# A change to a kernel

A Trainium2 kernel in raw Bass. Each change is traced through the code before it is run; then its result is given, and at the end why.

## The inputs

From the reference program:

~~~python
kernel_name = 'mk_seq_postln_d1_jaxref_r4_906d6c'
~~~

The reference program's inputs, by name, type and shape:

~~~text
L0_attn_x: float32 [8, 512, 256]
L0_attn_W_in: float32 [256, 768]
L0_attn_b_in: float32 [768]
L0_attn_short_w: float32 [768, 3]
L0_attn_short_b: float32 [768]
L0_attn_W1: float32 [3, 64]
L0_attn_b1: float32 [64]
L0_attn_f1: float32 [64]
L0_attn_W2: float32 [64, 64]
L0_attn_b2: float32 [64]
L0_attn_f2: float32 [64]
L0_attn_W3: float32 [64, 256]
L0_attn_b3: float32 [256]
L0_attn_filter_bias: float32 [256]
L0_attn_W_out: float32 [256, 256]
L0_attn_b_out: float32 [256]
L0_ffn_gate_w: float32 [16, 256]
L0_ffn_w1: float32 [16, 128, 256]
L0_ffn_w3: float32 [16, 128, 256]
L0_ffn_w2: float32 [16, 256, 128]
L0_ffn_sw1: float32 [128, 256]
L0_ffn_sw3: float32 [128, 256]
L0_ffn_sw2: float32 [256, 128]
~~~

## The kernel

This version passes the check below. Parts that the changes do not touch are left out, as marked.

~~~python
from contextlib import ExitStack
import numpy as np
import concourse.bass as bass
from concourse import mybir
F32 = mybir.dt.float32
F32R = mybir.dt.float32r
I32 = mybir.dt.int32
U32 = mybir.dt.uint32
ALU = mybir.AluOpType
ACT = mybir.ActivationFunctionType
AXX = mybir.AxisListType.X
P = 128
B, L, D = 8, 512, 256
TT = L // P
DC = D // P
UC = 3 * DC
NF = L // 2 // P
HF = 64
E, TOPK, HID = 16, 4, 128
PARTS = TOPK + 1
NTOK = B * L
ROW = D + 2
UNROLL = 8
# ... lines 24 to 30 stand in the diff
NTILE = most_tiles(B)
# ... lines 32 to 40 stand in the diff
NROWS = E * REGION + SPARE * P
SEG = NCLASS * E
W13, W2 = E * DC * 2 * HID, E * D
NPART = 4
PART = W13 // NPART
LOW = 1024
GROUPS = (range(7), range(7, 13), range(13, TT * TOPK))
END_GROUPS = ((range(5), range(5, 10), range(10, TT * TOPK)), (range(7), range(7, 12), range(12, TT * TOPK)))
NPAD = (E + SPARE) * P
EPS = 1e-5
ROUND = 1.5 * 2.0 ** 23
PI2_HI, PI2_MID, PI2_LO = 6.28125, 0.0019350051879882812, 3.019916050561733e-07
PI_MAX = 3.1415925
def shape_constants():
    n = np.concatenate([np.arange(0, L, 2), np.arange(1, L, 2)])
    ang = np.pi * np.outer(n, 2 * np.arange(L // 2) + 1) / (2 * L)
    fwd = np.concatenate([np.cos(ang), -np.sin(ang)], 1)
    inv = np.concatenate([np.cos(ang.T), -np.sin(ang.T)], 0) / L
    t = np.arange(L, dtype=np.float32) / np.float32(L - 1)
    a = np.float32(2.0 * np.pi) * np.arange(L, dtype=np.float32) / np.float32(L)
    ph = np.float32(0.0001) * a
    pe = np.stack([t, np.cos(ph), -np.sin(ph)], 0).astype(np.float32)
    dmax, dmin = np.log(0.01) / 0.3, np.log(0.01) / 1.5
    deltas = np.abs(np.linspace(dmax, dmin, D).astype(np.float32))
    decay = np.exp(-t[:, None] * deltas[None, :]).astype(np.float32)
    p = np.arange(P)
    tri = (p[:, None] < p[None, :]).astype(np.float32)
    dest = (P * np.arange(TT)[None, :, None] + p[:, None, None]) * PARTS + np.arange(TOPK)[None, None, :]
    pad = np.zeros((NPAD, ROW), np.int32)
    pad[:, ROW - 1] = NTOK * PARTS + np.arange(NPAD)
    pos = np.stack([p, GTILE[0] + p], 1)
    step = np.where(np.arange(SEG) % E == E - 1, 1 - E, 1)
    step[-1] = 0
    tile_at = np.concatenate([pos, P * pos, np.tile(step, (P, 1))], 1)
    return {
        "c_fwd": fwd.astype(np.float32),
        "c_inv": inv.astype(np.float32),
        "c_pe": np.ascontiguousarray(pe[:, ::-1]),
        "c_decay": np.ascontiguousarray(decay[::-1][n]),
        "c_ident": np.eye(P, dtype=np.float32),
        "c_tri": tri,
        "c_eidx": np.tile(np.arange(E, dtype=np.float32), (P, 1)),
        "c_base": np.tile(REGION * np.arange(E, dtype=np.float32), (P, 1)),
        "c_dest": dest.reshape(P, TT * TOPK).astype(np.int32),
# ... lines 85 to 87 left out
def after(eng, sem, value):
    if not isinstance(value, int) or value > 0:
# ... lines 90 to 94 left out
def build(nc, io, out):
    ctx = ExitStack()
    with ctx:
# ... lines 98 to 117 left out
        dest = sb("dest", [P, TT * TOPK], I32)
# ... lines 119 to 135 left out
        row = sb("row", [P, TT, TOPK, ROW])
# ... lines 137 to 144 left out
        onehot = sb("onehot", [P, TT, TOPK, E])
        maskp = sb("maskp", [P, 2 * TT + 1, E])
        base = sb("base", [P, E])
        slot_e = sb("slot_e", [P, TT, E])
        slot_f = sb("slot_f", [P, TT * TOPK])
        slot = [sb(f"slot{q}", [P, TT * TOPK], U32) for q in range(2)]
# ... lines 151 to 162 left out
        cuts = sb("cuts", [P, NCLASS, E])
        edge = sb("edge", [P, NCLASS + 1, E])
# ... lines 165 to 173 left out
        tab_e = sb("tab_e", [1, 2 * AT_Y + NTILE + 2 * UNROLL], I32)
# ... lines 175 to 205 left out
        ty = sb("ty", [P, UNROLL, D])
# ... lines 207 to 212 left out
        row_last = sb("row_last", [P, TT, TOPK, ROW])
# ... lines 214 to 218 left out
        yb_end = [w13_hi[:, t * TOPK * D:(t + 1) * TOPK * D].bitcast(F32) for t in range(TT)]
# ... lines 220 to 240 left out
        scattered = sem("scattered")
        stored = [sem(f"stored{q}") for q in range(2)]
        cut_made, tabled, pad_made, padded, tab_made, tab_ready = (
            sem(n) for n in ("cut_made", "tabled", "pad_made", "padded", "tab_made", "tab_ready"))
# ... lines 245 to 250 left out
        res_out = [sem(f"res_out{u}") for u in range(UNROLL)]
# ... lines 252 to 258 left out
        TAB_AT = ((0, 3, 7, 11), (17, 21, 25, 29))
        ZEROED = 8 + UC
        BATCH_ROWS = 16 * TT * TOPK
# ... lines 262 to 264 left out
        SPREAD = E // UNROLL
        LAST_B = TURN_B + 1
        END_B = B - 1
        ACC_STORED = (B // 2, B // 2 - 1)
        END_HALF = TT // 2
        block = ctx.enter_context(nc.Block())
        def batches(eng, body, first=3, end=B - 1):
            for i in range(first):
                body(i, i % 2, i // 2)
            with eng.Fori((first + 1) // 2, (end + 1) // 2) as h:
                body(2 * h - 1, 1, h - 1)
                body(2 * h, 0, h)
            for i in range(end, B + 1):
                body(i, i % 2, i // 2)
        def in_tail(b):
            return isinstance(b, int) and b >= LAST_B
        def is_last(b):
            return isinstance(b, int) and b == END_B
        def on_pe(b, t):
            return in_tail(b) and t % 2 == 1
        def pe_sums(b, t):
            return 2 * (b - LAST_B) + (t + 1) // 2
        def dve_adds(b, t):
            if in_tail(b):
                return 12 * LAST_B + 6 * (b - LAST_B) + 3 * (t // 2)
            return 12 * b + 3 * t
        def is0(i):
            return isinstance(i, int) and i == 0
        def is1(i):
            return isinstance(i, int) and i == 1
        def has_next(i):
            return not (isinstance(i, int) and i >= B - 1)
        def two_next(i):
            return not (isinstance(i, int) and i >= B - 2)
        def is_end(i):
            return isinstance(i, int) and i == B - 1
        def has_this(i):
            return not (isinstance(i, int) and i == B)
        def x1_bank(i, c):
            return c if is_end(i) else 6 + c
        def zT_bank(i):
            return 4 if is0(i) else 6
# ... lines 307 to 317 stand in the diff
                    between(g)
            with eng.Fori(first // 2, (NSUM if last else NTURN) // 2) as h:
# ... lines 320 to 326 stand in the diff
                for u in range(2 * j, min(2 * j + 2, UNROLL)):
                    last(TURN_B, TURN_B % 2, TURN_B // 2, u)
            for u in range(UNROLL):
                last(LAST_B, LAST_B % 2, LAST_B // 2, u)
            end()
        def back(g, j, q, h, d):
            n = (d - j + PAIRS - 1) // PAIRS
            if n > 0:
                g, j, q, h = g - n, j - d + n * PAIRS, (q - n) % 2, h + (q - n) // 2 if (q - n) // 2 else h
            else:
                j = j - d
            if isinstance(g, int) and not 0 <= g < NTURN:
                return None
            return g, j, q, h, g * PAIRS + j
        @block.sync
        def _(sp):
            for dst, name in ((pe, "c_pe"), (fw1, "W1"), (fpar[:, :], "fpar")):
                sp.dma_start(dst, io[name]).then_inc(ld_net, 16)
            sp.dma_start(xT[:, :, :], io["xT"][0].rearrange("(c p) t -> p c t", p=P)).then_inc(ld_xT, 16)
            sp.dma_start(fw2, io["W2"]).then_inc(ld_net2, 16)
            sp.dma_start(fw3, io["W3b"]).then_inc(ld_decay, 16)
            sp.dma_start(ident[:, :], io["c_ident"]).then_inc(ld_ident, 16)
            sp.wait_ge(ld_xT, 16)
            sp.wait_ge(ld_win, 16)
            sp.dma_start(decay[:, :, :], io["c_decay"].rearrange("(t p) d -> p t d", p=P)).then_inc(ld_decay, 16)
            sp.dma_start(fwd[:, :, :], io["c_fwd"].rearrange("(t p) f -> p t f", p=P)).then_inc(ld_fwd, 16)
            sp.dma_start(inv[:, :, :], io["c_inv"].rearrange("(f p) t -> p f t", p=P)).then_inc(ld_inv, 16)
            sp.dma_start(xtok[:, :, :], io["x"][0].rearrange("(t p) d -> p t d", p=P)).then_inc(ld_xtok, 16)
            sp.dma_start(w_out[:, :, :], io["W_out"].rearrange("(c p) n -> p c n", p=P)).then_inc(ld_out, 16)
            sp.dma_start(bout[:, :], io["b_out"].partition_broadcast(P)).then_inc(ld_out, 16)
            sp.dma_start(gate[:, :, :], io["gate"].rearrange("(c p) n -> p c n", p=P)).then_inc(ld_ffn, 16)
            sp.dma_start(sw13[:, :, :], io["sw13"].rearrange("(c p) n -> p c n", p=P)).then_inc(ld_ffn, 16)
            sp.dma_start(sw2[:, :], io["sw2"]).then_inc(ld_ffn, 16)
            sp.dma_start(base[:, :], io["c_base"]).then_inc(ld_route, 16)
            for dst, name in ((tri, "c_tri"), (eidx, "c_eidx"), (base0, "c_base"), (dest, "c_dest"), (tile_at, "c_tile")):
                sp.dma_start(dst[:, :], io[name]).then_inc(ld_route, 16)
            def load_xT(i):
                sp.wait_ge(pe_u, UC * i)
                sp.dma_start(xT[:, :, :], io["xT"][i].rearrange("(c p) t -> p c t", p=P)).then_inc(ld_xT, 16)
            def table_row(g):
                sp.wait_ge(tab_made, g + 1)
                for n, (tab, at) in enumerate(((tab_row, 0), (tab_e, 2 * AT_Y))):
                    at += g * GTILE[0]
                    sp.dma_start(tab[0:1, at:at + GTILE[g]], tab_col[g][0:GTILE[g], n:n + 1]).then_inc(tab_ready, 16)
            def pad(e, at):
                sp.dma_start(rows_d[bass.ds(at, P), :].bitcast(I32), io["c_pad"][e * P:(e + 1) * P, :]).then_inc(padded, 16)
            def body(i, q, h):
                if two_next(i):
                    load_xT(i + 2)
                if isinstance(i, int) and i == 2:
                    sp.dma_start(rows_d[E * REGION:, :].bitcast(I32), io["c_pad"][E * P:, :]).then_inc(ld_dump, 16)
                if isinstance(i, int) and i == LAST_B + 1:
                    sp.wait_ge(dve_conv, 2 * VC * B)
                    sp.wait_ge(pool_conv, 2 * DC * B)
                    sp.wait_ge(pe_u, UC * B)
                    k = E // NPART
                    for n in range(NPART):
                        sp.dma_start(w13_lo[:, n * PART:(n + 1) * PART].bitcast(F32).rearrange("p (e c n) -> p e c n", e=k, c=DC),
                                     io["w13"][n * k:(n + 1) * k].rearrange("e (c p) n -> p e c n", p=P)).then_inc(ld_w13[n], 16)
                    sp.wait_ge(pe_fwd, 2 * NF * B)
                    sp.wait_ge(dve_Y, 2 * NF * B)
                    sp.dma_start(w2_lo[:, :].bitcast(F32).rearrange("p (e d) -> p e d", e=E),
                                 io["w2"].rearrange("e h d -> h e d")).then_inc(ld_w2, 16)
                    table_row(0)
                if has_next(i):
                    sp.wait_ge(dve_r, 2 * (i + 1))
                    sp.dma_start(xtok[:, :, :], io["x"][i + 1].rearrange("(t p) d -> p t d", p=P)
                                 ).then_inc(ld_xtok, 16)
            load_xT(1)
            batches(sp, body, 3, B - 3)
            sp.wait_ge(ld_dump, 16)
            sp.wait_ge(scattered, BATCH_ROWS * CUTS[0])
            sp.wait_ge(tab_ready, 32)
            sp.wait_ge(dve_r, 2 * B)
            first_row, pad_at, calls = [], [], []
            def turn(g, j, q, h):
# ... lines 403 to 411 stand in the diff
                after(sp, t_yc, 2 * (g * PAIRS + j + 1) - RING)
                for u in (2 * j, 2 * j + 1):
                    sp.dma_start(xt[:, q * UNROLL + u, :], rows_d[bass.ds(first_row[u], P), :]).then_inc(ld_xt[q * UNROLL + u], 16)
            def pads():
                sp.wait_ge(pad_made, 1)
                for half in range(SPREAD):
                    at = load_several(sp, pad_row[0:1, half * UNROLL:(half + 1) * UNROLL], UNROLL, f"pad{half}", NROWS - P)
# ... lines 419 to 438 stand in the diff
                if b:
                    sp.wait_ge(ln_bn, TT * (B + b - 1) + t + 1)
                at = (b * L + t * P) * PARTS
                sp.dma_start(yb[t], parts_d[at:at + P * PARTS, :].rearrange("(p k) d -> p (k d)", k=PARTS)).then_inc(ld_last[t], 16)
            def end():
                for n in range(UNROLL):
                    sp.wait_ge(res_out[n], 16 * NTURN)
                for t in range(TT):
                    at = (END_B * L + t * P) * PARTS
                    sp.dma_start(yb_end[t].rearrange("p (k d) -> p k d", k=TOPK),
                                 parts_d[at:at + P * PARTS, :].rearrange("(p k) d -> p k d", k=PARTS)[:, 0:TOPK, :]
                                 ).then_inc(end_ld[t], 16)
                sp.wait_ge(f_ob, 1)
# ... lines 452 to 458 stand in the diff
        @block.gpsimd
        def _(pool):
            def round_x(i):
                after(pool, pe_u, UC * i)
                pool.dma_start(xT_hi[:, :, :], io["xT"][i].rearrange("(c p) t -> p c t", p=P)).then_inc(ld_xhi, 16)
            def rest_x(i):
                pool.wait_ge(ld_xT, 16 * (i + 1))
                pool.wait_ge(ld_xhi, 16 * i)
                nc.gpsimd.tensor_tensor(out=xT_lo[:, :, :], in0=xT[:, :, :], in1=xT_hi[:, :, :].bitcast(F32),
                                        op=ALU.subtract).then_inc(pool_xlo, 1)
            def add_bias(i):
                pool.wait_ge(ld_xtok, 16 * (i + 1))
                nc.gpsimd.tensor_tensor(out=xtok[:, :, :], in0=xtok[:, :, :],
                                        in1=bout[:, :].unsqueeze(1).broadcast_to([P, TT, D]),
                                        op=ALU.add).then_inc(pool_xb, 1)
            def add_tap(i, q, c):
                pool.wait_ge(act_tap, 2 * DC * i + DC + c + 1)
                nc.gpsimd.tensor_tensor(out=x0[q][:, c, :], in0=x0[q][:, c, :], in1=prodA[:, c, :], op=ALU.add).then_inc(pool_conv, 1)
            def add_newest(i, q, c):
                pool.wait_ge(pool_conv, 2 * (DC * i + c) + 1)
                nc.gpsimd.tensor_tensor(out=x0[q][:, c, :], in0=x0[q][:, c, :], in1=up[VC + c][:, 2:], op=ALU.add).then_inc(pool_conv, 1)
            round_x(1)
            pool.wait_ge(dve_z, DC)
            for c in range(DC):
                add_tap(0, 0, c)
                add_newest(0, 0, c)
            rest_x(1)
            pool.wait_ge(ld_out, 32)
            add_bias(0)
            def body(i, q, h):
                if is0(i):
                    pool.dma_start(w13_hi[:, :].rearrange("p (e c n) -> p e c n", e=E, c=DC),
                                   io["w13"].rearrange("e (c p) n -> p e c n", p=P)).then_inc(ld_moe, 16)
                    pool.dma_start(w2_hi[:, :].rearrange("p (e d) -> p e d", e=E),
                                   io["w2"].rearrange("e h d -> h e d")).then_inc(ld_moe, 16)
                third = not (is0(i) or is1(i))
                if third:
                    pool.wait_ge(pe_x1T, DC * i)
                    scatters(i - 2, q, groups_of(i - 2)[1])
                if not has_this(i):
# ... lines 499 to 504 left out
                if not is0(i) and has_this(i):
# ... lines 506 to 508 left out
                if third and has_this(i):
# ... lines 510 to 518 left out
                if not is0(i):
                    pool.wait_ge(dve_slot, SLOT_N * i)
                    pool.wait_ge(dve_row, 3 * i)
                    if not (isinstance(i, int) and i >= B - 1):
# ... lines 523 to 525 left out
            def groups_of(b):
                return END_GROUPS[b - B + 2] if isinstance(b, int) and b >= B - 2 else GROUPS
            def scatters(b, q, group):
                for n in group:
                    if isinstance(b, int) and b >= B - 2 and n % TOPK == 0:
                        pool.wait_ge(act_row, TT * b + n // TOPK + 1)
                    scatter(n, q, row_of(b))
            def scatter(n, q, src):
                pool.indirect_dma_start(
                    out=rows_d, out_offset=bass.IndirectOffsetOnAxis(ap=slot[q][:, n:n + 1], axis=0),
                    in_=src[:, n // TOPK, n % TOPK, :], in_offset=None).then_inc(scattered, 16)
            batches(pool, body, 3, B - 3)
# ... lines 538 to 540 left out
            def behind(k, pairs):
                return min(k + pairs + 1, NTURN * PAIRS) if isinstance(k, int) else k + pairs + 1
            def turn(g, j, q, h):
                pair = back(g, j, q, h, AT_Y)
                if pair:
# ... lines 546 to 550 left out
                    for u in (2 * v, 2 * v + 1):
# ... lines 552 to 554 left out
                        pool.indirect_dma_start(
                            out=parts_d,
                            out_offset=bass.IndirectOffsetOnAxis(ap=goes[:, q_ * UNROLL + u:q_ * UNROLL + u + 1].bitcast(U32), axis=0),
                            in_=ty[:, u, :], in_offset=None
                        ).then_inc(res_out[u], 16)
            def last(b, q, h, u):
                if 0 < b <= TURN_B and u == 0:
                    pool.wait_ge(ln_var, B + b)
                    pool.wait_ge(act_x1, TT * (B + b - 1))
                    nc.gpsimd.tensor_tensor(out=rstd[:, :], in0=var[:, :], in1=mhalf[:, :], op=ALU.pow).then_inc(f_root, 1)
            def end():
                pass
            tiles(pool, turn, 2, None, last, end)
        @block.tensor
        def _(pe_e):
# ... lines 570 to 654 left out
            def body(i, q, h):
                if has_this(i):
# ... lines 657 to 664 left out
                if not is0(i):
                    transpose_x1(i, q)
                    if is_end(i):
                        gates(i)
                if has_this(i):
# ... lines 670 to 681 left out
                if is_end(i):
# ... lines 683 to 685 left out
                elif not has_this(i):
# ... lines 687 to 695 left out
                if has_this(i) and not is_end(i):
# ... lines 697 to 700 left out
            def transpose_x1(i, q):
                pe_e.wait_ge(act_x1, TT * i)
                if is_end(i):
                    pe_e.wait_ge(dve_acc, 2 * (i - 1))
                elif has_this(i):
# ... lines 706 to 747 left out
            batches(pe_e, body)
# ... lines 749 to 751 left out
            def products(parts, x, ps, first, last):
# ... lines 753 to 755 left out
                return te_.matmul(ps, x_lo, w_hi, start=False, stop=last)
            expert, calls = [], []
            def load_experts(g):
                calls.append(g)
                n = 2 * (PAIRS - AT_H + AT_Y)
                expert[:] = load_several(pe_e, tab_e[0:1, bass.ds(g * UNROLL, n)], n, f"expert{len(calls)}", E - 1)
            def turn(g, j, q, h):
# ... lines 763 to 765 left out
                if pair:
                    _, v, _, _, k = pair
                    if isinstance(k, int) and k == 0:
# ... lines 769 to 774 left out
                if pair:
                    _, v, _, _, k = pair
                    if isinstance(k, int) and k == 0:
# ... lines 778 to 788 left out
                    if isinstance(k, int) and k == 0:
                        shared_out(B, 6)
                pair = back(g, j, q, h, 0)
                if pair:
                    for a in range(2):
                        at = q * UNROLL + 2 * j + a
# ... lines 795 to 800 left out
                if pair:
                    _, v, _, _, k = pair
                    if isinstance(k, int) and k == 0:
# ... lines 804 to 813 left out
            def sum_one(b, t):
# ... lines 815 to 821 left out
                if is_last(b):
                    part = [yb_end[t][:, k * D:(k + 1) * D] for k in range(TOPK)] + [acc[:, t, :]]
# ... lines 824 to 826 left out
            def last(b, q, h, u):
                if in_tail(b) and u % 2 == 0 and on_pe(b, u // 2):
                    sum_one(b, u // 2)
            def end():
                sum_one(END_B, 1)
                sum_one(END_B, 3)
            tiles(pe_e, turn, 4, second_table, last, end)
        @block.scalar
        def _(act):
# ... lines 836 to 883 left out
            def store_acc(i, q):
                act.wait_ge(dve_acc, 2 * (i + 1))
                sc.dma_start(parts_d[bass.ds(i * L * PARTS, L * PARTS), :].rearrange("(t p k) d -> p t k d", p=P, k=PARTS)[:, :, TOPK, :],
# ... lines 887 to 901 left out
            def body(i, q, h):
                if has_this(i):
# ... lines 904 to 910 left out
                if not has_this(i):
                    fill_rows(i - 2, q, range(2))
                if has_this(i):
                    copy_even(i, 1, pe_fwd, act_even)
                if has_this(i) and not (is0(i) or is1(i)):
# ... lines 916 to 922 left out
                if not has_this(i):
# ... lines 924 to 930 left out
                if not has_this(i):
                    fill_rows(i - 2, q, range(3, TT))
                    fill_rows(i - 1, 1 - q)
                if not is0(i) and not is_end(i):
                    silu(i - 1)
                if not has_this(i):
# ... lines 937 to 939 left out
                if has_this(i):
# ... lines 941 to 948 left out
            def fill_rows(i, q, ts=range(TT)):
                if row_of(i) is row:
                    after(act, scattered, BATCH_ROWS * i)
                for t in ts:
                    sc.copy(row_of(i)[:, t, :, 0:D], x1[q][:, t:t + 1, :].broadcast_to([P, TOPK, D])).then_inc(act_row, 1)
            batches(act, body)
            def turn(g, j, q, h):
# ... lines 956 to 972 left out
                if pair:
                    g_, v, q_, _, k = pair
                    act.wait_ge(t_y, k + 1)
                    for u in (2 * v, 2 * v + 1):
                        after(act, res_out[u], 16 * g_)
                    at = q_ * UNROLL + 2 * v
                    sc.copy(goes[:, at:at + 2], xt[:, at:at + 2, D + 1].bitcast(I32)).then_inc(t_goes, 1)
                    for n, u in enumerate((2 * v, 2 * v + 1)):
                        sc.activation(ty[:, u, :], bank[6 + v % 2][:, n * D:(n + 1) * D], ACT.Identity,
                                      scale=xt[:, q_ * UNROLL + u, D:D + 1]).then_inc(t_yc, 1)
# ... lines 983 to 995 left out
            def last(b, q, h, u):
                t = u // 2
                if b > TURN_B and u == 0:
                    drain_root(b - 1)
                if in_tail(b) and u % 2 and on_pe(b, t):
                    copy_sum(b, q, t)
                if b:
                    if u in (5, 6):
                        finish(b - 1, 1 - q, h if q else h - 1, u - 5)
                    if u == 7:
                        store(b - 1, 1 - q)
# ... lines 1007 to 1013 left out
            def end():
# ... lines 1015 to 1034 left out
            tiles(act, turn, 2, None, last, end)
        @block.vector
        def _(dve):
# ... lines 1038 to 1042 left out
            ve.memset(cuts[:, :, :], 0.0).then_inc(zeroed, 1)
# ... lines 1044 to 1132 left out
                    dve.wait_ge(pool_conv, 2 * DC * (i + 1))
                def split(ap):
                    return ap.rearrange("p s (h d) -> p s h d", d=D)
                ve.tensor_tensor(prodA[:, :, :], V[:, :, :], spec[:, f, :, :], ALU.mult).then_inc(dve_mul, 1)
                ve.tensor_tensor(split(prodB[:, :, :]), split(V[:, :, :]), split(spec[:, f, :, :])[:, :, ::-1, :],
                                 ALU.mult).then_inc(dve_mul, 1)
                dve.wait_ge(dve_mul, n + 2)
                ve.tensor_tensor(V[:, :, 0:D], prodA[:, :, 0:D], prodA[:, :, D:], ALU.subtract).then_inc(dve_prod, 1)
                ve.tensor_tensor(V[:, :, D:], prodB[:, :, 0:D], prodB[:, :, D:], ALU.add).then_inc(dve_prod, 1)
                dve.wait_ge(dve_prod, n + 2)
                if f == 0:
                    after(dve, pe_y, DC * i)
                ve.tensor_tensor(Y[:, f, 0, :], V[:, 0, :], V[:, 1, :], ALU.add).then_inc(dve_Y, 1)
                ve.tensor_tensor(Y[:, f, 1, :], V[:, 0, :], V[:, 1, :], ALU.subtract).then_inc(dve_Y, 1)
            def body(i, q, h):
                if has_this(i):
                    for f in range(NF):
                        product(i, f)
                        if is_end(i) and f == 0:
                            logits(i)
                if has_next(i):
                    for n in range(VC):
                        conv(i + 1, n)
                    make_z(i + 1)
                if is_end(i):
                    top(i)
                if has_this(i):
                    after(dve, pe_o, 2 * i)
                    for c in range(DC):
                        dve.wait_ge(pe_y, DC * i + c + 1)
                        dve.wait_ge(pool_conv, 2 * DC * (i + 1))
                        ve.scalar_tensor_tensor(yx[:, c, :].rearrange("p (m s) -> p m s", s=2),
                                                bank[4 + c][:, :].rearrange("p (s m) -> p m s", s=2), f_bias[:, c:c + 1],
                                                x0[q][:, c, :].rearrange("p (m s) -> p m s", s=2),
                                                ALU.add, ALU.mult).then_inc(dve_y, 1)
                if is_end(i):
                    slots(i, q, h, 6)
                    residual(i)
                    norm_scales(i)
                    dve.wait_ge(ld_moe, 32)
# ... lines 1173 to 1179 stand in the diff
                    low13(2)
                    gated(i - 1)
                    logits(i, 4)
                    low13(3)
                    top(i)
                    add_shared(i - 1, 1 - q, h - 1 if q == 0 else h)
                    for n in range(4, 6):
                        low13(n)
                    slots(i, q, h, 5)
                    dve.wait_ge(dve_slot, SLOT_N * (i - 1) + 2)
                    ve.tensor_copy(pad_row[:, :], base[0:1, :]).then_inc(pad_made, 1)
                    end_rows(i - 1)
                    for n in range(6, W13 // LOW):
                        low13(n)
                    for n in range(W2 // LOW):
                        low2(n)
                    return
                if not is0(i):
                    logits(i)
                    top(i)
                    gated(i)
                residual(i)
                if not is0(i):
                    add_shared(i, q, h)
                norm_scales(i)
                if not is0(i):
                    slots(i, q, h, 6)
                    end_rows(i - 1)
            def low13(n):
                if n % (PART // LOW) == 0:
                    dve.wait_ge(ld_w13[n // (PART // LOW)], 16)
                at = slice(n * LOW, (n + 1) * LOW)
                ve.tensor_tensor(w13_lo[:, at], w13_lo[:, at].bitcast(F32), w13_hi[:, at].bitcast(F32),
                                 ALU.subtract).then_inc(lo_made, 1)
            def low2(n):
                if n == 0:
                    dve.wait_ge(ld_w2, 16)
                at = slice(n * LOW, (n + 1) * LOW)
                ve.tensor_tensor(w2_lo[:, at], w2_lo[:, at].bitcast(F32), w2_hi[:, at].bitcast(F32),
                                 ALU.subtract).then_inc(lo_made, 1)
            def logits(i, at=0):
# ... lines 1221 to 1224 left out
                ve.tensor_tensor(lg[:, :, :], lgt, lmax[:, :].unsqueeze(2).broadcast_to([P, TT, E]),
                                 ALU.subtract).then_inc(dve_lg, 1)
            def top(i):
                n0 = TOP_N * (i - 1)
                dve.wait_ge(act_exp, i)
                dve.sem_inc(dve_seen, 1)
                for t in range(TT):
                    ve.max(m8[:, t, :], ex[:, t, :]).then_inc(dve_top, 1)
                dve.wait_ge(dve_top, n0 + TT)
                ve.tensor_reduce(out=den[:, :], in_=m8[:, :, 0:TOPK], axis=AXX, op=ALU.add).then_inc(dve_top, 1)
                for t in range(TT):
                    ve.max_index(i8[:, t, :], m8[:, t, :], ex[:, t, :]).then_inc(dve_top, 1)
                dve.wait_ge(dve_top, n0 + 2 * TT + 1)
                ve.reciprocal(rden[:, :], den[:, :]).then_inc(dve_top, 1)
                ve.tensor_tensor(onehot[:, :, :, :],
                                 eidx[:, :].unsqueeze(1).unsqueeze(1).broadcast_to([P, TT, TOPK, E]),
                                 i8[:, :, 0:TOPK].unsqueeze(3).broadcast_to([P, TT, TOPK, E]),
                                 ALU.is_equal).then_inc(dve_top, 1)
                dve.wait_ge(dve_top, n0 + 2 * TT + 3)
                after(dve, pe_rank, i - 1)
                ve.tensor_reduce(out=maskp[:, TT:2 * TT, :], in_=onehot[:, :, :, :].rearrange("p t k e -> p t e k"),
                                 axis=AXX, op=ALU.add).then_inc(dve_top, 1)
            def gated(i):
                dve.wait_ge(act_silu, i)
                ve.tensor_tensor(aT[:, :], bank[3][:, :], aT[:, :], ALU.mult).then_inc(dve_aT, 1)
            def add_shared(i, q, h, at=0):
                after(dve, stored[q], 16 * h)
                for a in range(2):
                    dve.wait_ge(pe_sh, 2 * (i - 1) + a + 1)
                    ve.tensor_tensor(acc[:, 2 * a:2 * a + 2, :], bank[at + a][:, :].rearrange("p (t d) -> p t d", d=D),
                                     x1[1 - q][:, 2 * a:2 * a + 2, :], ALU.add).then_inc(dve_acc, 1)
            def slots(i, q, h, at):
                n0 = SLOT_N * (i - 1)
                rank = bank[at][:, 0:(TT + 1) * E].rearrange("p (t e) -> p t e", e=E)
                dve.wait_ge(pe_rank, i)
                ve.tensor_tensor(slot_e[:, :, :], rank[:, 0:TT, :], base[:, :].unsqueeze(1).broadcast_to([P, TT, E]),
                                 ALU.add).then_inc(dve_slot, 1)
                dve.wait_ge(dve_slot, n0 + 1)
                ve.tensor_tensor(base[:, :], base[:, :], rank[:, TT, :], ALU.add).then_inc(dve_slot, 1)
                ve.tensor_tensor(onehot[:, :, :, :], onehot[:, :, :, :],
                                 slot_e[:, :, :].unsqueeze(2).broadcast_to([P, TT, TOPK, E]), ALU.mult).then_inc(dve_slot, 1)
                dve.wait_ge(dve_slot, n0 + 3)
                ve.tensor_reduce(out=slot_f[:, :], in_=onehot[:, :, :, :].rearrange("p t k e -> p (t k) e"),
# ... lines 1268 to 1282 stand in the diff
                for a in range(2):
                    dve.wait_ge(pe_o, 2 * i + a + 1)
                    ve.tensor_tensor(r[:, 2 * a:2 * a + 2, :].rearrange("p t d -> p (t d)"), bank[4 + a][:, :],
                                     xtok[:, 2 * a:2 * a + 2, :].rearrange("p t d -> p (t d)"), ALU.add).then_inc(dve_r, 1)
                dve.wait_ge(dve_r, 2 * (i + 1))
                for t in range(TT):
                    norm_stats(r, t)
                norm_var(i)
            def end_rows(i):
                if row_of(i) is row:
                    after(dve, scattered, BATCH_ROWS * i)
                ve.tensor_tensor(row_of(i)[:, :, :, D], m8[:, :, 0:TOPK], rden[:, :].unsqueeze(2).broadcast_to([P, TT, TOPK]),
                                 ALU.mult).then_inc(dve_row, 1)
                ve.tensor_copy(row_of(i)[:, :, :, D + 1].bitcast(I32), dest[:, :].rearrange("p (t k) -> p t k", k=TOPK)
                               ).then_inc(dve_row, 1)
                dve.wait_ge(dve_row, 3 * i + 2)
                ve.tensor_scalar(dest[:, :], dest[:, :], L * PARTS, None, ALU.add).then_inc(dve_row, 1)
            def table(g, parts=range(4)):
                for part in parts:
                    steps = [TAB_AT[g][part]]
                    def step(ins):
                        steps[0] += 1
                        ins.then_inc(tabled, 1)
                        dve.wait_ge(tabled, steps[0])
                    if part == 0:
                        if g:
                            step(ve.tensor_copy(cuts[:, NCLASS - 1, :], base[:, :]))
                        step(ve.tensor_tensor(cnt[:, 0, :], cuts[:, 0, :], base0[:, :], ALU.subtract))
                        step(ve.scalar_tensor_tensor(cnt[:, 1:, :], cuts[:, 1:, :], float(P - 1),
                                                     base0[:, :].unsqueeze(1).broadcast_to([P, NCLASS - 1, E]),
                                                     ALU.add, ALU.subtract))
                        step(ve.tensor_copy(cnt_i, cnt))
                    if part == 1:
                        step(ve.tensor_scalar(cnt_i, cnt_i, P.bit_length() - 1, None, ALU.arith_shift_right))
                        step(ve.tensor_copy(edge[:, 1:, :], cnt_i))
                        step(ve.tensor_tensor(cnt, edge[:, 1:, :], edge[:, 0:NCLASS, :], ALU.subtract))
                        step(ve.tensor_tensor_scan(cend, ones[:, 0:SEG], cnt.rearrange("p k e -> p (k e)"), 0.0, ALU.mult, ALU.add))
                    if part == 2:
                        step(ve.tensor_tensor(cnt, edge[:, 1:, :], cend.rearrange("p (k e) -> p k e", e=E), ALU.subtract))
                        step(ve.scalar_tensor_tensor(cnt, cnt, float(P), base0[:, :].unsqueeze(1).broadcast_to([P, NCLASS, E]),
                                                     ALU.mult, ALU.add))
                        val, mv = cnt.rearrange("p k e -> p (k e)"), move
                        step(ve.tensor_tensor(mv[:, 0:SEG - 1], val[:, 1:SEG], val[:, 0:SEG - 1], ALU.subtract))
                        step(ve.tensor_scalar(mv[:, SEG - 1:SEG], edge[:, NCLASS, E - 1:E], float(-P), float(REGION), ALU.mult, ALU.add))
                    if part == 3:
                        step(ve.tensor_scalar(past[:, 0, :], cend, tile_at[:, g:g + 1], None, ALU.is_le))
                        step(ve.tensor_tensor(past[:, 1, :], past[:, 0, :], tile_at[:, 4:4 + SEG], ALU.mult))
                        step(ve.tensor_tensor(past[:, 0, :], past[:, 0, :], move, ALU.mult))
                        step(ve.tensor_reduce(out=tab_f, in_=past, axis=AXX, op=ALU.add))
# ... lines 1332 to 1338 stand in the diff
                pair = back(g, j, q, h, AT_A)
                if pair:
                    _, v, _, _, k = pair
                    dve.wait_ge(t_ahi, k + 1)
                    ve.tensor_tensor(taT_lo[:, v % 2, :, :].rearrange("p a t -> p (a t)"), bank[4 + v % 2][:, 0:2 * P],
                                     taT_hi[:, v % 2, :, :].rearrange("p a t -> p (a t)").bitcast(F32), ALU.subtract
                                     ).then_inc(t_alo, 1)
                pair = back(g, j, q, h, AT_H)
                if pair:
                    _, v, _, _, k = pair
                    dve.wait_ge(t_sl, k + 1)
                    ve.tensor_tensor(ta[:, v % 2, :, :], bank[2 + v % 2][:, :].rearrange("p (a n) -> p a n", a=2)[:, :, HID:],
                                     tsl[:, v % 2, :, :], ALU.mult).then_inc(t_a, 1)
                pair = back(g, j, q, h, 0)
                if pair:
                    _, v, _, _, k = pair
                    dve.wait_ge(t_xhi, k + 1)
                    ve.tensor_tensor(xtT_lo[:, v % 2, :, :, :].rearrange("p a c t -> p (a c t)"), bank[v % 2][:, :],
                                     xtT_hi[:, v % 2, :, :, :].rearrange("p a c t -> p (a c t)").bitcast(F32), ALU.subtract
                                     ).then_inc(t_xlo, 1)
                    if isinstance(k, int) and k == 1:
                        gated(B)
                    if isinstance(k, int) and k == 2:
                        add_shared(B, B % 2, B // 2, 6)
            def sum_parts(b, q, t, part):
                n = dve_adds(b, t)
                dst, src = s1[q][:, t, :], yb_end[t] if is_last(b) else yb[t]
                fifth = acc[:, t, :] if is_last(b) else src[:, TOPK * D:PARTS * D]
                if part == 0:
                    if is_last(b):
                        dve.wait_ge(end_ld[t], 16)
                    else:
                        dve.wait_ge(ld_last[t], 16 * (b + 1))
                    dve.wait_ge(act_x1, TT * (B + b - 1))
                    ve.tensor_tensor(src[:, 0:2 * D], src[:, 0:2 * D], src[:, 2 * D:4 * D], ALU.add).then_inc(f_add, 1)
                    dve.wait_ge(f_add, n + 1)
                    ve.tensor_tensor(dst, src[:, 0:D], src[:, D:2 * D], ALU.add).then_inc(f_add, 1)
                if part == 1:
                    dve.wait_ge(f_add, n + 2)
                    ve.tensor_tensor(dst, dst, fifth, ALU.add).then_inc(f_add, 1)
                    dve.wait_ge(f_add, n + 3)
# ... lines 1380 to 1383 left out
            def norm_end(b):
                if b < TURN_B:
                    dve.wait_ge(f_root, b + 1)
                else:
                    dve.wait_ge(drain_sd, b - TURN_B + 1)
                    ve.reciprocal(rstd[:, :], sd[:, :]).then_inc(drain_rstd, 1)
                    dve.wait_ge(drain_rstd, b - TURN_B + 1)
# ... lines 1391 to 1410 left out
            def last(b, q, h, u):
                if b and u == 0:
                    norm_var(B + b - 1)
                if b and u == 4:
                    norm_end(b - 1)
                if not on_pe(b, u // 2):
                    sum_parts(b, q, u // 2, u % 2)
                elif u % 2:
                    pe_stats(b, q, u // 2)
            def end():
# ... lines 1421 to 1436 left out
            tiles(dve, turn, 2, None, last, end)
# ... lines 1438 to 1471 left out
~~~

## The check

Each version is built for the chip and then run in the instruction-level simulator with its race detector on. The run must end, and the outputs must be finite and agree with the reference within bounds. A version can fail by a data race, a semaphore race, a deadlock, NaN or inf, wrong values, a read of memory that it has not written, or a refusal by the build. The simulator fills memory that was never written with NaN and refuses most reads of bytes that still belong to an earlier tile.

## Change 1, to the kernel above

~~~diff
--- before.py
+++ after.py
@@ -24,7 +24,7 @@
 AT_H, AT_A, AT_Y = 2, 4, 5
 PAIRS = UNROLL // 2
 RING = 2 * UNROLL
-CUTS = (2, 4, 6, 7)
+CUTS = (3, 5, 6, 7)
 NCLASS = len(CUTS) + 2
 def most_tiles(batches):
     return -(-((batches * L * TOPK + E * (P - 1)) // P) // UNROLL) * UNROLL
@@ -32,9 +32,10 @@
 NTURN, NTURN2 = NTILE // UNROLL, most_tiles(CUTS[-1]) // UNROLL
 SPLIT = 2
 TURN_B = B - 3
-NSUM = NTURN - SPLIT * TURN_B
+NSUM = NTURN - SPLIT * (TURN_B - 1)
+UNITS = UNROLL * TURN_B
 TFULL = (CUTS[0] * L * TOPK - E * (P - 1)) // P // UNROLL
-GTILE = [CUTS[-2] * L * TOPK // P // UNROLL * UNROLL]
+GTILE = [(B - 2) * L * TOPK // P // UNROLL * UNROLL]
 GTILE.append(NTILE - GTILE[0])
 SPARE = NTILE - B * L * TOPK // P
 REGION = B * L + P
@@ -307,11 +308,14 @@
         def row_of(i):
             return row_last if isinstance(i, int) and i == B - 1 else row
         def tiles(eng, turn, first, between=None, last=None, end=None):
-            def group(g, q, h, b=None):
+            def group(g, q, h, sums=False):
                 for j in range(PAIRS):
                     turn(g, j, q, h)
-                    if b is not None:
-                        last(b, b % 2, b // 2, (g - NSUM) % SPLIT * PAIRS + j)
+                    if sums:
+                        step, steps = (g - NSUM) * PAIRS + j, (NTURN - NSUM) * PAIRS
+                        for n in range(UNITS * step // steps, UNITS * (step + 1) // steps):
+                            b = n // UNROLL
+                            last(b, b % 2, b // 2, n % UNROLL)
             for g in range(first):
                 group(g, g % 2, g // 2)
                 if between:
@@ -320,7 +324,7 @@
                 group(2 * h, 0, h)
                 group(2 * h + 1, 1, h)
             for g in range(NSUM, NTURN):
-                group(g, g % 2, g // 2, (g - NSUM) // SPLIT)
+                group(g, g % 2, g // 2, True)
             for j in range(AT_Y):
                 g = NTURN + j // PAIRS
                 turn(g, j % PAIRS, g % 2, g // 2)
@@ -403,9 +407,6 @@
                 if not back(g, j, q, h, 0):
                     return
                 if j == 0:
-                    if isinstance(g, int) and g == TFULL:
-                        sp.wait_ge(scattered, BATCH_ROWS * B)
-                        sp.wait_ge(padded, 16 * E)
                     calls.append(g)
                     first_row[:] = load_several(sp, tab_row[0:1, bass.ds(g * UNROLL, UNROLL)], UNROLL,
                                                 f"row{len(calls)}", NROWS - P)
@@ -419,20 +420,22 @@
                     for u in range(UNROLL):
                         pad(half * UNROLL + u, at[u])
             def between(g):
+                if g == 1:
+                    pads()
+                if g == 2:
+                    table_row(1)
                 if g == TFULL - 1:
-                    pads()
-                if g == TFULL:
-                    table_row(1)
-                if g == TFULL + 1:
                     sp.wait_ge(tab_ready, 64)
+                    sp.wait_ge(scattered, BATCH_ROWS * B)
+                    sp.wait_ge(padded, 16 * E)
             def last(b, q, h, u):
                 if u == 1:
                     if b == 0:
                         for n in range(2):
                             sp.wait_ge(stored[n], 16 * ACC_STORED[n])
-                    if in_tail(b) or q == 0:
+                    if b in (0,) + CUTS:
                         for n in range(UNROLL):
-                            sp.wait_ge(res_out[n], 16 * (most_tiles(b + 1 if in_tail(b) else b + 2) // UNROLL))
+                            sp.wait_ge(res_out[n], 16 * (most_tiles(min(c for c in CUTS if c > b)) // UNROLL))
                 if u % 2:
                     load_part(b, u // 2)
             def load_part(b, t):
@@ -452,7 +455,7 @@
                 sp.wait_ge(act_x1, TT * 2 * B - 1)
                 sp.dma_start(out[END_B, L // 2:, :].rearrange("(t p) d -> p t d", p=P), ob[END_B % 2][:, END_HALF:, :]
                              ).then_inc(end_stored, 16)
-            tiles(sp, turn, 4, between, last, end)
+            tiles(sp, turn, TFULL, between, last, end)
             sp.wait_ge(stored[0], 16 * (ACC_STORED[0] + B // 2))
             sp.wait_ge(stored[1], 16 * (ACC_STORED[1] + B // 2))
             sp.wait_ge(end_stored, 16)
@@ -1173,7 +1176,7 @@
                     for n in range(2):
                         low13(n)
                     end_rows(i - 1)
-                    dve.wait_ge(cut_made, 3 * (B // 2 - 1) + 1)
+                    dve.wait_ge(cut_made, CUTS[-3] + 3)
                     table(0)
                     return
                 if not has_this(i):
@@ -1268,15 +1271,16 @@
                                  axis=AXX, op=ALU.add).then_inc(dve_slot, 1)
                 dve.wait_ge(dve_slot, n0 + 4)
                 ve.tensor_copy(slot[1 - q][:, :], slot_f[:, :]).then_inc(dve_slot, 1)
-                if q == 0 and has_this(i):
+                late = i - CUTS[-2] if isinstance(i, int) else -1
+                if q == 1 and late < 0:
                     ve.tensor_copy(cuts[:, 0:2, :], cuts[:, 2:3, :].broadcast_to([P, 2, E])).then_inc(cut_made, 1)
-                    dve.wait_ge(cut_made, 3 * h - 2)
-                    ve.tensor_copy(cuts[:, 2, :], cuts[:, 3, :]).then_inc(cut_made, 1)
-                    dve.wait_ge(cut_made, 3 * h - 1)
+                    dve.wait_ge(cut_made, 2 * h + 1)
                     dve.wait_ge(dve_slot, n0 + 2)
-                    ve.tensor_copy(cuts[:, 3:, :], base[:, :].unsqueeze(1).broadcast_to([P, NCLASS - 3, E])).then_inc(cut_made, 1)
-                if is_end(i):
-                    ve.tensor_copy(cuts[:, NCLASS - 2:, :], base[:, :].unsqueeze(1).broadcast_to([P, 2, E])).then_inc(cut_made, 1)
+                    ve.tensor_copy(cuts[:, 2:, :], base[:, :].unsqueeze(1).broadcast_to([P, NCLASS - 2, E])).then_inc(cut_made, 1)
+                if 0 <= late < 2:
+                    dve.wait_ge(cut_made, CUTS[-3] + 1 + late)
+                    ve.tensor_copy(cuts[:, 3 + late:, :], base[:, :].unsqueeze(1).broadcast_to([P, NCLASS - 3 - late, E])
+                                   ).then_inc(cut_made, 1)
             def residual(i):
                 after(dve, act_x1, TT * i)
                 dve.wait_ge(pool_xb, i + 1)
@@ -1332,7 +1336,7 @@
                         step(ve.tensor_scalar(tab_col[g][:, 0:1], tab_f[:, 0:1], tile_at[:, 2 + g:3 + g], None, ALU.add))
                         step(ve.tensor_copy(tab_col[g][:, 1:2], tab_f[:, 1:2]))
                         ve.sem_inc(tab_made, 1)
-            batches(dve, body)
+            batches(dve, body, 3, B - 3)
             def turn(g, j, q, h):
                 if isinstance(g, int) and g == 1:
                     table(1, (j,))
~~~

### Trace

1. Hunks in order.
 - CUTS becomes (3,5,6,7).
 - NSUM changes, UNITS is new, and GTILE[0] is now derived from B - 2.
 - `group` spreads 40 sum units over the steps of the last turns.
 - The SP `turn` loses its TFULL waits.
 - SP `between` is renumbered and takes those waits.
 - SP `last` takes new `res_out` thresholds.
 - SP `tiles` starts with `first = TFULL`.
 - The `cut_made` wait before `table(0)` changes.
 - `slots` writes `cuts` differently.
 - The DVE `batches` call gains `end = B - 3`.

2. Constants. `most_tiles(b)` rounds 16b+15 up to a multiple of 8:
 - b=3: 63→64, 8 turns
 - b=5: 96, 12 turns
 - b=6: 112, 14 turns
 - b=7: 128, 16 turns
 - b=8: 144, so NTURN=18

 TURN_B=5, NSUM=18-2*4=10 (even, so the two-turn Fori fits) and UNITS=40. TFULL=(6144-2032)//128//8=4, also even. GTILE[0]=96 as before, so table sizes and `tile_at` columns keep their values. NCLASS stays 6.

3. `cuts` contents. Under `batches(dve, body, 3, 5)`, i=0,1,2 are ints, the Fori runs h=2 only (i=3,4), then 5 to 8 are ints. Could `late` be wrong for a symbolic i? It is negative for i=3 and 4 either way, and of these only i=3 has q=1, which is meant to cut.
 - i=1: cuts[0:2]=0, cuts[2:]=count(1)
 - i=3: cuts[0:2]=count(1), cuts[2:]=count(3)
 - i=5: cuts[0:2]=count(3), cuts[2:]=count(5)
 - i=6: late=0, cuts[3:]=count(6)
 - i=7: late=1, cuts[4:]=count(7)
 - i=8: late=2, nothing; `table(1)` later sets cuts[5] to base

 The result is 3,3,5,6,7,8, which matches CUTS with a floor class and a final class. Shapes agree: cuts[3:] is 3 wide against NCLASS-3, and cuts[4:] is 2 wide.

4. `cut_made` values. The odd passes have h=0,1,2 and wait for 1, 3, 5 after increments 1, 3, 5; their second copies give 2, 4, 6. At i=6 the wait is 5+1+0=6, giving 7; at i=7 it is 7, giving 8. `table(0)` waits for CUTS[-3]+3=8. Every value is reachable and exact.

5. Does the first copy at i=3 read cuts[2] unordered? Its writer at i=1 raises `cut_made` to 2, and no `cut_made` wait precedes the read. However, DVE has since waited on later DVE increments, for instance `dve.wait_ge(dve_slot, n0 + 4)` in slots(2) and slots(3). The Trainium skill gives VectorE a strict FIFO queue and says one intervening DVE op removes the stale read; here there are many ops, plus completion waits on some of them. `base` is covered by `dve_wait` on `dve_slot` n0+2 at odd i, and by n0+4 for the late copies. Ordering holds.

6. A name correction to step 5: the line is `dve.wait_ge(dve_slot, n0 + 2)`. The conclusion stands.

7. Early tiles. Turns 0 to 3 read 32 tiles after `sp.wait_ge(scattered, BATCH_ROWS * CUTS[0])`, that is 768. Could batch 3's scatters fill the count? `end_rows(3)` waits for scattered 768 before making its rows, and pool waits for `dve_row`, so they cannot start. Class 0 holds at least ceil(4112/128)=33 full tiles, so all 32 tiles contain only rows of batches 0 to 2.

8. Removed waits. `scattered` for all 8 batches and `padded` leave turn g==TFULL and appear in `between(3)`, called after group 3 because SP's `first` is 4. They precede load 4. Pads now fly during loads 2 and 3, but pads start at the final `base`, past every class 0 row, so the bytes are disjoint. `between(2)` waits for tab_made 2, which DVE produces in its turn g==1 from loads SP has already issued. No cycle forms. The PE's `second_table` is left out; its literal 4 is unchanged, and nothing printed ties it to TFULL.

9. Tables. Table 0 covers tiles 0 to 95 with cuts 3,3,5,6,7,7. The first six batches need at least 96 tiles, so those entries use only final cuts. The table 1 wait at `between(3)` is far ahead of turn 12, where its tiles start.

10. Sum units. There are 32 steps over turns 10 to 17. Step 0 gives n=0, step 1 n=1, step 2 n=2, step 3 n=3,4; step 19 gives 23,24, step 20 gives 25, step 31 gives 38,39. The floor ranges tile 0..39 with no gap. b=n//8 runs 0 to 4, and the tail supplies b=5 and 6.

11. Are parts complete when loaded? SP waits at u=1:
 - b=0: min above 0 is 3, 8 turns, covers batches 0 to 2
 - b=3: 12 turns, covers 3 and 4
 - b=5: 14 turns
 - b=6: 16 turns

 b=7 would empty the `min`, but `last` is never called with 7; `end` waits for NTURN. Batches 1, 2 and 4 rest on the earlier wait. Sums of ceilings for three batches are at most 63 tiles, within 64.

12. Deadlock in the sums. At step 1, SP has loaded pairs to k=41 and needs turn 7's scatter, k=31, due at position 36, before any engine reaches sums at k=40. At step 20 (g=15, j=0, k=60) SP needs pair 47. DVE may already be blocked at unit 24 in step 19 (position 59) on `ld_last`, but it has finished `t_alo` through k=55. SP's load there needs t_yc 2*61-16=106, pairs to 52. All are available.

13. Two units in one step. DVE unit 2t needs SP unit 2t+1, at most one step later. SP's `ln_bn` wait concerns b-1. DVE u=4 needs pool u=0, and ACT u=5 follows DVE u=4. All engines walk the same n order, so no reversed pair appears.

14. Forecast. No fault was found. The riskiest access is the read of cuts[2] across batches, closed by the FIFO and the later `dve_slot` waits. The next is the early loads of turns 2 and 3, closed by the 768 wait and the 33-tile bound. The unseen `second_table` is the remaining doubt. The version is expected to pass.

Verdict before the run: it passes the check (chance of passing: 82 in 100).

### Result

The version passed the check. It also gave the right result on a Trainium2 chip.

## Why change 1 passed

A near version deadlocked:

~~~text
DeadlockException: Deadlock detected!
simulate(): machine quiescent with 7 timeline(s) still parked — deadlock:
  Core 0: DVE waits for an instruction of its own.
  The program has branches, so an instruction said to be still to come may never run.
  Core 0: DVE is stuck at I-9930 (TensorCopy, kernel.py:1282): cut_made (Sem174) is 6 and must be >= 7. DVE I-9930 (TensorCopy, kernel.py:1282) would add 1, but DVE is stuck at it.
  Core 0: SP is stuck at I-123 (DMACopy, kernel.py:374): tab_made (Sem178) is 0 and must be >= 1. DVE I-10000 (EventSemaphore, just before kernel.py:1215) would add 1, but comes 39 instructions after I-9930, where DVE is stuck; 1 more instruction would add to it.
[cut]
~~~

From that version to this one:

~~~diff
--- before.py
+++ after.py
@@ -1337,5 +1337,5 @@
                         step(ve.tensor_copy(tab_col[g][:, 1:2], tab_f[:, 1:2]))
                         ve.sem_inc(tab_made, 1)
-            batches(dve, body)
+            batches(dve, body, 3, B - 3)
             def turn(g, j, q, h):
                 if isinstance(g, int) and g == 1:
~~~

The weak point is the bookkeeping of `cut_made`. In `slots`, `late = i - CUTS[-2] if isinstance(i, int) else -1` only recognises a batch index that is a Python int. With `CUTS = (3, 5, 6, 7)`, the late copies must run at both i = 6 and i = 7.

`batches(dve, body, 3, B - 3)` makes this hold. Its Fori runs only h = 2 (i = 3, 4), and 5 to 8 are ints. The odd passes i = 1, 3, 5 add two each, giving 6. At i = 6 the wait for 5 + 1 + 0 = 6 is met and the copy gives 7. At i = 7 the wait for 7 is met and the copy gives 8, the value `CUTS[-3] + 3` asks before `table(0)`.

The near version called `batches(dve, body)`, whose default end B - 1 = 7 runs h = 2, 3, so i = 5 and 6 are symbolic. At i = 6, q is 0 and `late` is -1, so no copy is emitted. At i = 7 the TensorCopy needs 7 and finds 6, as the message says of I-9930. The `tab_made` increment comes later on DVE, so SP's I-123 is stuck behind it.

The deciding rule comes from the code: every increment that a later wait counts must be emitted by some pass, looped or unrolled, before that wait; the late copies are emitted only in unrolled passes.

The trace in hindsight. The forecast was right. Step 3 decided it, by expanding `batches` into looped and unrolled passes and asking whether `late` could be wrong for a symbolic i; step 4 then counted 1 to 8 on `cut_made`, and those counts match the near version's 6 against 7. Step 8 leaves `second_table` open because its lines are left out, and step 12 argues over scalar-engine code that is partly left out. The pass settles both for the simulated run, together with the early loads of step 7. The single run on the chip gave the right result, but does not by itself prove the ordering argued in step 5 for every schedule.

To carry over. When a code path is guarded by `isinstance(i, int)` and its increments feed exact semaphore waits, expand the loop helper with its real bounds and check that each required index arrives as an int on the engine that does the increment.
